# A change to a kernel

A Trainium2 kernel in raw Bass. Each change is traced through the code before it is run; then its result is given, and at the end why.

## The inputs

From the reference program:

~~~python
kernel_name = 'mk_adaln_d1_jaxref_r8_0be8da'
~~~

The reference program's inputs, by name, type and shape:

~~~text
L0_attn_x: float32 [8, 512, 128]
L0_attn_pre_norm_w: float32 [128]
L0_attn_conv_w: float32 [128, 1, 4]
L0_attn_conv_b: float32 [128]
L0_attn_w_a: float32 [128, 128]
L0_attn_w_i: float32 [128, 128]
L0_attn_w_v: float32 [128, 128]
L0_attn_out_proj_w: float32 [128, 128]
L0_attn_decay_bias: float32 [128]
L0_attn_ffn_norm_w: float32 [128]
L0_attn_w_gate_up: float32 [1024, 128]
L0_attn_w_down: float32 [128, 512]
L0_ffn_gamma: float32 [128]
L0_ffn_beta: float32 [128]
L0_ffn_Wr: float32 [128, 8]
L0_ffn_br: float32 [8]
L0_ffn_W1: float32 [8, 128, 512]
L0_ffn_b1: float32 [8, 512]
L0_ffn_W2: float32 [8, 512, 128]
L0_ffn_b2: float32 [8, 128]
L0_c: float32 [8, 128]
L0_wmod: float32 [128, 768]
~~~

## The kernel

This version passes the check below. Parts that the changes do not touch are left out, as marked.

~~~python
import math
from contextlib import ExitStack
import concourse.bass as bass
from concourse import mybir
F32 = mybir.dt.float32
BF16 = mybir.dt.bfloat16
U32 = mybir.dt.uint32
I32 = mybir.dt.int32
ALU = mybir.AluOpType
ACT = mybir.ActivationFunctionType
AX_X = mybir.AxisListType.X
P = 128
CHUNK = 64
TAPS = 4
TOP = 2
WAYS = 2
RING = 8
Y_RING = 4
LN_EPS = 1e-5
RMS_EPS = 1e-6
A_MIN = 1e-10
LOG_A_MIN = math.log(A_MIN)
OM_MIN = 1e-8
GATE_MIN = 0.25
SA, CA, GA, SB, CB, GB = range(6)
RES, TMP, SCR, CONV, AA, II, OM, LL, CD, EE = range(10)
F_RES, F_TMP, F_SILU, F_XN, F_IN, F_ACT = 0, 1, 2, 4, 5, 6
F_XNT = F_ACT + 3
LN_AT = (0, 2, 2)
def layer_kernel(nc, x, cT, wmod, conv_w, conv_b, pre_w, w_aT, w_iT, w_vT, out_wT, decay_b, ffn_w, w_guT, w_dT,
                 gamma, beta, w_r, b_r, w1, b1_by_feature, w2, b2, ident, scan_mask, iota, partition_id, out):
    B, T, D = x.shape
    E, _, F = w1.shape
    NT = T // P
    TT = B * NT
    G = B // WAYS
    FC = F // P
    GC = w_guT.shape[1] // P // 2
    NC = T // CHUNK
    HALVES = 2
    HT, HB = TT // HALVES, B // HALVES
    HS = -(-((TOP * HT * P + E * (P - 1)) // P) // RING) * RING
    ST = HALVES * HS
    HQ, QN = HS // RING, ST // RING
    assert QN - HQ - 1 >= HB
    mods_dram = nc.dram_tensor("mods_scratch", [B, 6 * D], F32, kind="Internal").ap()
    shift_dram = nc.dram_tensor("shift_scratch", [1, E * D], F32, kind="Internal").ap()
    xn_dram = nc.dram_tensor("xn_scratch", [TT * P, D], F32, kind="Internal").ap()
    y_dram = [nc.dram_tensor(f"y_scratch{h}", [HS * P, D], F32, kind="Internal").ap() for h in range(HALVES)]
    with ExitStack() as ctx:
        def sb(name, shape, dt=F32):
            return ctx.enter_context(nc.sbuf_tensor(name, shape, dt))
        def sem(name):
            return ctx.enter_context(nc.semaphore(name))
        def sems(name, n):
            return [sem(f"{name}{i}") for i in range(n)]
        banks = [ctx.enter_context(nc.psum_tensor(f"bank{i}", [P, 512], F32)) for i in range(8)]
        xs = sb("xs", [P, B, NT, D])
        mods = sb("mods", [P, B, 6, D])
# ... lines 60 to 77 left out
        work = [sb(f"mixer{p}", [P, 10, T]) for p in range(WAYS)] + [sb(f"ffn{p}", [P, 10, T]) for p in range(WAYS)]
        mix_buf, ffn_buf = work[:WAYS], work[WAYS:]
# ... lines 80 to 86 left out
        sumsq = [sb(f"sumsq{p}", [P, NT]) for p in range(3 * WAYS)]
        end_in = [sb(f"end_in{p}", [P, NC]) for p in range(WAYS)]
        state = [sb(f"state{p}", [P, NC + 1]) for p in range(WAYS)]
        probs = sb("probs", [P, TT, E])
        row_max, row_sum = sb("row_max", [P, TT]), sb("row_sum", [P, TT])
        best = sb("best", [P, TT, 8])
        best_at = sb("best_at", [P, TT, 8], U32)
        at_f = sb("at_f", [P, TOP, TT])
        count_bf = sb("count_bf", [P, TT, E], BF16)
        before = sb("before", [P, P], BF16)
        ones_bf = sb("ones_bf", [P, P], BF16)
# ... lines 98 to 101 left out
        pos_f, pos = sb("pos_f", [P, TOP, TT]), sb("pos", [P, TOP, TT], U32)
# ... lines 103 to 105 left out
        zeros_bf = sb("zeros_bf", [P, 2 * HS], BF16)
        token_f, token_of = sb("token_f", [P, ST]), sb("token_of", [P, ST], U32)
        expert_of = sb("expert_of", [1, ST], U32)
        x_at = sb("x_at", [P, 2, RING // 2], U32)
        y_at = sb("y_at", [P, 3, TOP * NT], U32)
        def flat(w, a, n, rows=P):
            return work[w][0:rows, a:a + -(-n // T), :].rearrange("p a t -> p (a t)")[:, 0:n]
        wmod_sb = flat(3, CD, 6 * D)
# ... lines 114 to 124 left out
        hot_slot = flat(3, 0, TOP * TT * P // 2).bitcast(BF16).rearrange("p (k t s) -> p k t s", k=TOP, t=TT)
        hot_tile = flat(2, 4, TOP * TT * HS // 2).bitcast(BF16).rearrange("p (k t s) -> p k t s", k=TOP, t=TT)
        token_part = flat(0, 0, TOP * TT * HS).bitcast(BF16).rearrange("p (k t a s) -> p k t a s", k=TOP, t=TT, a=2)
        x_slots = [work[1][:, 8 + r // 4, (r % 4) * D:(r % 4 + 1) * D] for r in range(RING)]
        xT_sb = [work[0][:, 4 + r, 0:P] for r in range(2)]
        w1_now = [work[0][:, 6 + r, :] for r in range(2)]
        hT_sb = [work[0][:, 8 + r, :] for r in range(2)]
        y_sb = [work[3][:, r, 0:D] for r in range(Y_RING)]
        y_got = [[work[2][:, 2 + 2 * h + k, :] for k in range(TOP)] for h in range(3)]
        mixed = [work[3][:, 4 + h, :] for h in range(3)]
        x_loaded, mods_loaded, xn_free = sems("x_loaded", WAYS), sems("mods_loaded", WAYS), sems("xn_free", WAYS)
        cond_loaded, small_loaded, mixer_w_loaded = sem("cond_loaded"), sem("small_loaded"), sem("mixer_w_loaded")
        ffn_w_loaded, expert_w_loaded, rows_loaded = sem("ffn_w_loaded"), sem("expert_w_loaded"), sem("rows_loaded")
# ... lines 138 to 159 left out
        h2_ready, h2_free, base_ready, xn_ready = (sem(n) for n in ("h2_ready", "h2_free", "base_ready", "xn_ready"))
        xnT_mm, xnT_copied, router_mm = sem("xnT_mm"), sem("xnT_copied"), sem("router_mm")
        logits_ready, biased, max_ready, shifted, exp_ready = (
            sem(n) for n in ("logits_ready", "biased", "max_ready", "shifted", "exp_ready"))
# ... lines 164 to 169 left out
        hot_ready, table_full, tokens_ready = sem("hot_ready"), sem("table_full"), sem("tokens_ready")
        x_at_ready = sem("x_at_ready")
        x_gathered, y_stored = sems("x_gathered", RING), sems("y_stored", Y_RING)
        xT_mm, xT_copied, w1_placed, hT_mm, hT_ready, y_mm, y_ready = (
            sem(n) for n in ("xT_mm", "xT_copied", "w1_placed", "hT_mm", "hT_ready", "y_mm", "y_ready"))
        pos_at_ready, y_gathered, out_stored = (sems(n, 3) for n in ("pos_at_ready", "y_gathered", "out_stored"))
        mix_first, mix_both, mix_gated, out_ready = (
            sems(n, 3) for n in ("mix_first", "mix_both", "mix_gated", "out_ready"))
        block = ctx.enter_context(nc.Block())
        DOWN_BANK = (0, 4)
        hr_buf = [buf[:, TMP] for buf in mix_buf]
        def ways(g):
            return () if g is None else range(WAYS)
        def seq(g, p):
            return g * WAYS + p + 1
        def in_rounds(eng, round_of):
            round_of(0, None, None)
            round_of(1, 0, None)
            with eng.Fori(2, G) as g:
                round_of(g, g - 1, g - 2)
            round_of(None, G - 1, G - 2)
            round_of(None, None, G - 1)
        def x_of(g, p):
            return xs[:, bass.ds(g * WAYS + p, 1)].rearrange("p b n d -> p (b n) d")
        def wait_apart(eng, settled, count, s, value):
            if not isinstance(value, int):
                value = eng.to_reg(value)
            eng.wait_ge(settled, count)
            eng.wait_ge(s, value)
        def after_first(s, n):
            return not isinstance(s, int) or s >= n
        def tiles(ap):
            return ap.rearrange("p (n d) -> p n d", d=D)
        def each_tile(row, n=NT):
            return row.unsqueeze(1).to_broadcast([P, n, row.shape[-1]])
        @block.sync
        def _(sp):
# ... lines 207 to 236 left out
            with sp.Fori(0, G) as g:
                for p in range(WAYS):
                    sp.wait_ge(xn_ready, seq(g, p))
                    sp.dma_start(xn_dram[bass.ds((g * WAYS + p) * T, T)].rearrange("(n p) d -> p n d", p=P),
                                 tiles(ffn_buf[p][:, F_XN])).then_inc(xn_free[p], 16)
            sp.wait_ge(xg_ready, B)
            sp.dma_start(b2_small, b2).then_inc(b2_loaded, 16)
# ... lines 244 to 246 left out
            sp.dma_start(shift_rows[:].rearrange("p e d -> p (e d)"),
                         shift_dram.to_broadcast([P, E * D])).then_inc(shift_loaded, 16)
            def store_y(half, q):
                for r in range(RING):
                    sp.wait_ge(y_ready, q * RING + r + 1)
                    sp.dma_start(y_dram[half][bass.ds((q * RING + r - half * HS) * P, P)],
                                 y_sb[r % Y_RING]).then_inc(y_stored[r % Y_RING], 16)
            def store_out(buf, b, use):
                sp.wait_ge(out_ready[buf], use + 1)
                sp.dma_start(out[bass.ds(b, 1)].rearrange("b t d -> (b t) d").rearrange("(n p) d -> p n d", p=P),
                             tiles(mixed[buf])).then_inc(out_stored[buf], 16)
            with sp.Fori(0, HQ) as q:
                store_y(0, q)
            store_y(1, HQ)
            with sp.Fori(HQ + 1, QN) as q:
                store_y(1, q)
                store_out(0, q - HQ - 1, q - HQ - 1)
            with sp.Fori(0, HB // 2) as pair:
                for h in range(2):
                    store_out(1 + h, HB + pair * 2 + h, pair)
            sp.wait_ge(out_stored[0], 16 * HB)
            for h in range(2):
                sp.wait_ge(out_stored[1 + h], 16 * (HB // 2))
        @block.tensor
        def _(pe):
            pe.wait_ge(cond_act, 1)
            pe.wait_ge(cond_loaded, 32)
            for h in range(2):
                pe.matmul(banks[h][0:B, 0:3 * D], cT_sb[:], wmod_sb[:, h * 3 * D:(h + 1) * 3 * D],
                          start=True, stop=True).then_inc(mods_mm, 1)
            pe.wait_ge(small_loaded, 16 * 7)
            pe.wait_ge(mixer_w_loaded, 16 * 4)
            pe.wait_ge(mods_step, 2)
            def turn(src, bank, done):
                for n in range(NT):
                    mm = pe.transpose(banks[bank][:, n * P:(n + 1) * P], src[:, n * P:(n + 1) * P], ident_sb[:])
                mm.then_inc(done, 1)
            def gate_up(g, chunks):
                for p in ways(g):
                    for c in range(GC):
                        if p * GC + c not in chunks:
                            continue
                        pe.wait_ge(hnT_copied, seq(g, p))
                        if p or c >= 2:
                            pe.wait_ge(act_ready, (g * WAYS + p) * GC + c - 1)
                        pe.matmul(banks[4 + 2 * (c % 2)][:], wgu_sb[:, c], turned[p][:],
                                  start=True, stop=True).then_inc(gate_mm, 1)
                        pe.matmul(banks[5 + 2 * (c % 2)][:], wgu_sb[:, GC + c], turned[p][:],
                                  start=True, stop=True).then_inc(up_mm, 1)
            def down(g, p):
                if g is not None:
                    pe.wait_ge(act_ready, (g * WAYS + p) * GC + GC)
                    for n in range(NT):
                        for c in range(GC):
                            mm = pe.matmul(banks[DOWN_BANK[p]][:, n * P:(n + 1) * P],
                                           ffn_buf[p][:, F_ACT + c, n * P:(n + 1) * P],
                                           wd_sb[:, c], start=(c == 0), stop=(c == GC - 1))
                    mm.then_inc(down_mm, 1)
            def turn_group(g, srcs, ready, done, copied):
                for p in ways(g):
                    pe.wait_ge(ready, seq(g, p))
                    if p:
                        pe.wait_ge(copied, seq(g, p - 1))
                    turn(srcs[p], 0, done)
# ... lines 311 to 359 left out
            pe.wait_ge(expert_w_loaded, 32)
            pe.wait_ge(logits_ready, G)
            for e in range(E):
                half, at = divmod(e * D, 512)
# ... lines 364 to 370 left out
            counts = count_bf[:].rearrange("p t e -> p (t e)")
            pe.matmul(banks[0][:, 0:TT * E], before[:], counts, start=True, stop=True)
            pe.matmul(banks[1][:, 0:TT * E], ones_bf[:], counts, start=True, stop=True).then_inc(ranks_mm, 1)
            pe.wait_ge(logits_ready, G)
            for h in range(HALVES):
                table = banks[2 + h][:, 0:2 * HS]
                pe.matmul(table, ones_bf[:], zeros_bf[:], start=True, stop=False)
                for k in range(TOP):
                    pe.wait_ge(hot_ready, h * TOP + k + 1)
                    with pe.Fori(0, HT // 8) as t8:
                        for m in range(8):
                            at = h * HT + t8 * 8 + m
                            pe.matmul(table, hot_slot[:, k, bass.ds(at, 1)].rearrange("p t s -> p (t s)"),
                                      token_part[:, k, bass.ds(at, 1)].rearrange("p t a s -> p (t a s)"),
                                      start=False, stop=False)
                pe.matmul(table, ones_bf[:], zeros_bf[:], start=False, stop=True).then_inc(table_full, 1)
            pe.wait_ge(experts_ready, 1)
            pe.wait_ge(shift_ready, 1)
            def turn_x(q, r):
                s = q * RING + r
                pe.wait_ge(x_gathered[r], q * 16 + 16)
                if after_first(s, 2):
                    pe.wait_ge(xT_copied, s - 1)
                pe.transpose(banks[4 + r % 2][:, 0:P], x_slots[r], ident_sb[:]).then_inc(xT_mm, 1)
            def expert(s):
                return pe.value_load(expert_of[0:1, bass.ds(s, 1)], min_val=0, max_val=E - 1)
            def first(q, r):
                s = q * RING + r
                pe.wait_ge(xT_copied, s + 1)
                pe.wait_ge(w1_placed, s + 1)
                if after_first(s, 2):
                    pe.wait_ge(hT_ready, s - 1)
                for c in range(FC):
                    mm = pe.matmul(banks[r % 2][:, c * P:(c + 1) * P], w1_now[r % 2][:, c * P:(c + 1) * P],
                                   xT_sb[r % 2], start=True, stop=True)
                mm.then_inc(hT_mm, 1)
            def second(q, r):
                s = q * RING + r
                e = expert(s)
                pe.wait_ge(hT_ready, s + 1)
                if after_first(s, 2):
                    pe.wait_ge(y_ready, s - 1)
                for c in range(FC):
                    mm = pe.matmul(banks[6 + r % 2][:, 0:D], hT_sb[r % 2][:, c * P:(c + 1) * P],
                                   w2_sb[:, bass.ds(e, 1), c].rearrange("p e d -> p (e d)"),
                                   start=(c == 0), stop=(c == FC - 1))
                mm.then_inc(y_mm, 1)
            stages = (turn_x, first, second)
            for s in range(RING):
                for lag, stage in enumerate(stages):
                    if s >= lag:
                        stage(*divmod(s - lag, RING))
            with pe.Fori(1, QN) as q:
                for r in range(RING):
                    for lag, stage in enumerate(stages):
                        stage(q if r >= lag else q - 1, (r - lag) % RING)
# ... lines 427 to 438 left out
            def mean_square(g, k, src, ready):
                for p in ways(g):
                    act.wait_ge(ready, seq(g, p))
                    for n in range(NT):
                        ins = nc.scalar.activation(tiles(mix_buf[p][:, (TMP, EE)[k]])[:, n], tiles(src[p])[:, n], ACT.Square,
                                                   scale=D ** -0.5, accum_out=sumsq[k * WAYS + p][:, n:n + 1])
                    ins.then_inc(rms_sum[k], 1)
            def over_rms(g, k, src, done):
                for p in ways(g):
                    act.wait_ge(rms_rstd[k], seq(g, p))
                    for n in range(NT):
                        ins = nc.scalar.activation(tiles(hr_buf[p])[:, n], tiles(src[p])[:, n], ACT.Copy,
                                                   scale=rstd[k * WAYS + p][:, n:n + 1])
                    ins.then_inc(done, 1)
            def silu(g, chunks):
                for p in ways(g):
                    for c in range(GC):
                        if p * GC + c not in chunks:
                            continue
                        act.wait_ge(gate_mm, (g * WAYS + p) * GC + c + 1)
                        if c >= 2:
                            act.wait_ge(act_ready, (g * WAYS + p) * GC + c - 1)
                        nc.scalar.activation(ffn_buf[p][:, F_SILU + c % 2], banks[4 + 2 * (c % 2)][:],
                                             ACT.Silu).then_inc(silu_ready, 1)
# ... lines 463 to 521 left out
            def copy_x(q, r):
                act.wait_ge(xT_mm, q * RING + r + 1)
                nc.scalar.copy(xT_sb[r % 2], banks[4 + r % 2][:, 0:P]).then_inc(xT_copied, 1)
            def relu_h(q, r):
                s = q * RING + r
                e = act.value_load(expert_of[0:1, bass.ds(s, 1)], min_val=0, max_val=E - 1)
                act.wait_ge(hT_mm, s + 1)
                for c in range(FC):
                    at = slice(c * P, (c + 1) * P)
                    ins = nc.scalar.activation(hT_sb[r % 2][:, at], banks[r % 2][:, at], ACT.Relu,
                                               bias=b1_cols[:, bass.ds(e, 1), c])
                ins.then_inc(hT_ready, 1)
# ... lines 534 to 544 left out
        def _(dve):
# ... lines 546 to 548 left out
            for p in range(WAYS):
                nc.vector.memset(padded[p][:, 0:TAPS - 1], 0.0).then_inc(pads_zero, 1)
                nc.vector.memset(state[p][:, 0:1], 0.0).then_inc(pads_zero, 1)
                nc.vector.memset(ffn_buf[p][:, F_XN, 0:1], 0.0).then_inc(xn_free[p], 16)
                nc.vector.memset(ffn_buf[p][:, F_RES, 0:1], 0.0).then_inc(h2_free, 1)
            dve.wait_ge(mods_step, 2)
            for row in (CA, CB):
                m = mods_small[:, row * D:(row + 1) * D]
# ... lines 557 to 587 left out
            def centred(g, k, src, dst, row_scale):
                for p in ways(g):
                    dve.wait_ge(ln_mv[k], seq(g, p))
                    for n in range(NT):
                        ins = nc.vector.scalar_tensor_tensor(
                            out=tiles(dst(p))[:, n], in0=src(p)[:, n], scalar=mv[LN_AT[k] * WAYS + p][:, n, 0:1],
                            in1=row_scale(p), op0=ALU.subtract, op1=ALU.mult)
                    ins.then_inc(xhat[k], 1)
            def shifted_rows(g, k, dst, row_shift):
                for p in ways(g):
                    dve.wait_ge(ln_rstd[k], seq(g, p))
                    dve.wait_ge(xhat[k], seq(g, p))
                    for n in range(NT):
                        h = tiles(dst(p))[:, n]
                        ins = nc.vector.scalar_tensor_tensor(
                            out=h, in0=h, scalar=rstd[LN_AT[k] * WAYS + p][:, n:n + 1], in1=row_shift(p),
                            op0=ALU.mult, op1=ALU.add)
                    ins.then_inc((h_ready, h2_ready, xn_ready)[k], 1)
            def row(g, p, k):
                return mods[:, bass.ds(g * WAYS + p, 1), k].rearrange("p b d -> p (b d)")
            def gated(g, chunks):
                for p in ways(g):
                    for c in range(GC):
                        if p * GC + c not in chunks:
                            continue
                        dve.wait_ge(silu_ready, (g * WAYS + p) * GC + c + 1)
                        dve.wait_ge(up_mm, (g * WAYS + p) * GC + c + 1)
                        nc.vector.tensor_tensor(ffn_buf[p][:, F_ACT + c], banks[5 + 2 * (c % 2)][:],
                                                ffn_buf[p][:, F_SILU + c % 2], ALU.mult).then_inc(act_ready, 1)
            def feed_out(g, p):
                if g is None:
                    return
                part = tiles(ffn_buf[p][:, F_RES])
                dve.wait_ge(down_mm, seq(g, p))
                dve.wait_ge(h2_free, seq(g, p))
                nc.vector.tensor_tensor(part, tiles(banks[DOWN_BANK[p]][:]),
                                        mods[:, bass.ds(g * WAYS + p, 1), GA].to_broadcast([P, NT, D]),
                                        ALU.mult).then_inc(ffn_gated, 1)
                dve.wait_ge(xg_ready, seq(g, p))
                dve.wait_ge(ffn_gated, seq(g, p))
                nc.vector.tensor_tensor(x_of(g, p), x_of(g, p), part, ALU.add).then_inc(x1_ready, 1)
            def h0(p):
                return h_next[p][:]
            def h2(p):
                return ffn_buf[p][:, F_RES]
            def xn(p):
                return ffn_buf[p][:, F_XN]
# ... lines 635 to 746 left out
            def link(ins):
                steps[0] += 1
                ins.then_inc(dve_step, 1)
                dve.wait_ge(dve_step, steps[0])
# ... lines 751 to 800 left out
            def one_hots(h):
                at = slice(h * HT, (h + 1) * HT)
                for k in range(TOP):
                    nc.vector.tensor_tensor(hot_slot[:, k, at], iota_sb[:].unsqueeze(1).to_broadcast([P, HT, P]),
                                            low_f[:, k, at].unsqueeze(2).to_broadcast([P, HT, P]), ALU.is_equal)
                    link(nc.vector.tensor_tensor(hot_tile[:, k, at],
                                                 iota_sb[:, 0:HS].unsqueeze(1).to_broadcast([P, HT, HS]),
                                                 high_f[:, k, at].unsqueeze(2).to_broadcast([P, HT, HS]), ALU.is_equal))
                    nc.vector.tensor_scalar(token_part[:, k, at, 0], hot_tile[:, k, at], part_sb[:], None, ALU.mult)
                    nc.vector.tensor_tensor(token_part[:, k, at, 1], hot_tile[:, k, at],
                                            tile_no[:, at].unsqueeze(2).to_broadcast([P, HT, HS]),
                                            ALU.mult).then_inc(hot_ready, 1)
            def tokens(h):
                at = slice(h * HS, (h + 1) * HS)
                dve.wait_ge(table_full, h + 1)
                link(nc.vector.tensor_scalar(token_f[:, at], banks[2 + h][:, HS:2 * HS], float(P), None, ALU.mult))
                nc.vector.tensor_tensor(token_of[:, at], banks[2 + h][:, 0:HS], token_f[:, at],
                                        ALU.add).then_inc(tokens_ready, 1)
            one_hots(0)
            dve.wait_ge(shift_mm, 1)
            dve.wait_ge(b2_loaded, 16)
            for half in range(E * D // 512):
                link(nc.vector.tensor_tensor(csum[:, half * 512:(half + 1) * 512], banks[4 + half][0:1, :],
                                             b2_small[:, half * 512:(half + 1) * 512], ALU.add))
            link(nc.vector.tensor_reduce(ctot, csum.rearrange("p (e d) -> p d e", d=D), AX_X, ALU.add))
            link(nc.vector.tensor_tensor(csum, b2_small, csum, ALU.subtract))
            nc.vector.tensor_tensor(csum.rearrange("p (e d) -> p e d", d=D), csum.rearrange("p (e d) -> p e d", d=D),
                                    ctot.unsqueeze(1).to_broadcast([1, E, D]), ALU.add).then_inc(shift_ready, 1)
            tokens(0)
            one_hots(1)
            tokens(1)
            dve.wait_ge(shift_loaded, 16)
            def expert(s):
                return dve.value_load(expert_of[0:1, bass.ds(s, 1)], min_val=0, max_val=E - 1)
            def place_w1(q, r):
                s = q * RING + r
                e = expert(s)
                if after_first(s, 2):
                    dve.wait_ge(hT_mm, s - 1)
                nc.vector.tensor_copy(w1_now[r % 2],
                                      w1_sb[:, bass.ds(e, 1)].rearrange("p e f -> p (e f)")).then_inc(w1_placed, 1)
            def add_shift(q, r):
                s = q * RING + r
                e = expert(s)
                dve.wait_ge(y_mm, s + 1)
                if after_first(s, Y_RING):
                    dve.wait_ge(y_stored[r % Y_RING], (q * (RING // Y_RING) + r // Y_RING) * 16)
                nc.vector.tensor_tensor(y_sb[r % Y_RING], banks[6 + r % 2][:, 0:D],
                                        shift_rows[:, bass.ds(e, 1)].rearrange("p e d -> p (e d)"),
                                        ALU.add).then_inc(y_ready, 1)
            def weigh_first(buf, b, use):
                dve.wait_ge(y_gathered[buf], (use + 1) * (TOP * NT * 16))
                if after_first(use, 1):
                    dve.wait_ge(out_stored[buf], use * 16)
                for n in range(NT):
                    ins = nc.vector.tensor_scalar(tiles(mixed[buf])[:, n], tiles(y_got[buf][0])[:, n],
                                                  best[:, bass.ds(b * NT + n, 1), 0], None, ALU.mult)
                ins.then_inc(mix_first[buf], 1)
            def add_second(buf, b, use):
                dve.wait_ge(mix_first[buf], use + 1)
                for n in range(NT):
                    ins = nc.vector.scalar_tensor_tensor(
                        out=tiles(mixed[buf])[:, n], in0=tiles(y_got[buf][1])[:, n],
                        scalar=best[:, bass.ds(b * NT + n, 1), 1], in1=tiles(mixed[buf])[:, n], op0=ALU.mult,
                        op1=ALU.add)
                ins.then_inc(mix_both[buf], 1)
            def gate(buf, b, use):
                dve.wait_ge(mix_both[buf], use + 1)
                nc.vector.tensor_tensor(tiles(mixed[buf]), tiles(mixed[buf]),
                                        mods[:, bass.ds(b, 1), GB].to_broadcast([P, NT, D]),
                                        ALU.mult).then_inc(mix_gated[buf], 1)
            def add_base(buf, b, use):
                dve.wait_ge(mix_gated[buf], use + 1)
                nc.vector.tensor_tensor(tiles(mixed[buf]), tiles(mixed[buf]),
                                        xs[:, bass.ds(b, 1)].rearrange("p b n d -> p (b n) d"),
                                        ALU.add).then_inc(out_ready[buf], 1)
            mix_steps = (weigh_first, add_second, gate, add_base)
            def ring_pass(q, mixes):
                for r in range(RING):
                    place_w1(q, r)
                    if after_first(q * RING + r, 2):
                        add_shift(q if r >= 2 else q - 1, (r - 2) % RING)
                    if mixes and r % 2:
                        mix_steps[r // 2](0, q - HQ - 1, q - HQ - 1)
            ring_pass(0, False)
            with dve.Fori(1, HQ + 1) as q:
                ring_pass(q, False)
            ring_pass(HQ + 1, True)
            with dve.Fori(HQ + 2, QN) as q:
                ring_pass(q, True)
            for r in range(RING - 2, RING):
                add_shift(QN - 1, r)
            def mix_pair(pair):
                for h in range(2):
                    for step in mix_steps:
                        step(1 + h, HB + pair * 2 + h, pair)
            mix_pair(0)
            with dve.Fori(1, HB // 2) as pair:
                mix_pair(pair)
        @block.gpsimd
        def _(pool):
            pool.wait_ge(consts_set, 1)
            def inverse_root(g, part, src, eps, start, mid, done):
                for p in ways(g):
                    at = part * WAYS + p
                    pool.wait_ge(start, seq(g, p))
                    nc.gpsimd.tensor_tensor(var_eps[at][:], src[at], eps[:], ALU.add).then_inc(mid, 1)
                for p in ways(g):
                    at = part * WAYS + p
                    pool.wait_ge(mid, seq(g, p))
                    nc.gpsimd.tensor_tensor(rstd[at][:], var_eps[at][:], neg_half[:], ALU.pow).then_inc(done, 1)
            def layer_norm(g, k):
                inverse_root(g, LN_AT[k], [m[:, :, 1] for m in mv], ln_eps, ln_mv[k], ln_var[k], ln_rstd[k])
            def rms_norm(g, k):
                inverse_root(g, k, [m[:] for m in sumsq], rms_eps, rms_sum[k], rms_var[k], rms_rstd[k])
            def row(g, p, k):
                return mods[:, bass.ds(g * WAYS + p, 1), k].to_broadcast([P, NT, D])
            def round_of(n, a, b):
# ... lines 919 to 937 left out
                for p in ways(b):
                    wait_apart(pool, consts_set, 1, h2_free, seq(b, p) + WAYS)
                    nc.gpsimd.tensor_tensor(x_of(b, p), x_of(b, p), tiles(ffn_buf[p][:, F_TMP]),
                                            ALU.add).then_inc(base_ready, 1)
                for p in ways(a):
                    pool.wait_ge(x2_ready, seq(a, p))
                    nc.gpsimd.tensor_tensor(tiles(mix_buf[p][:, II]), tiles(ffn_buf[p][:, F_IN]), row(a, p, GA),
                                            ALU.mult).then_inc(x2_gated, 1)
                for p in ways(a):
                    wait_apart(pool, consts_set, 1, x2_gated, seq(a, p))
                    nc.gpsimd.tensor_tensor(x_of(a, p), x_of(a, p), tiles(mix_buf[p][:, II]),
                                            ALU.add).then_inc(xg_ready, 1)
            in_rounds(pool, round_of)
            half = RING // 2
            pool.wait_ge(tokens_ready, 1)
            for p in range(WAYS):
                pool.wait_ge(xn_free[p], 16 * (G + 1))
            def gather_x(q):
                for h in range(2):
                    at = x_at[:, h]
                    if after_first(q, 1):
                        for r in range(half):
                            pool.wait_ge(x_gathered[h * half + r], q * 16)
                        pool.wait_ge(xT_mm, (q - 1) * RING + (h + 1) * half)
                    nc.gpsimd.tensor_copy(at, token_of[:, bass.ds(q * RING + h * half, half)]).then_inc(x_at_ready, 1)
                    wait_apart(pool, tokens_ready, 1, x_at_ready, q * 2 + h + 1)
                    for r in range(half):
                        pool.indirect_dma_start(
                            x_slots[h * half + r], None, xn_dram,
                            bass.IndirectOffsetOnAxis(ap=at[:, r:r + 1], axis=0)).then_inc(x_gathered[h * half + r], 16)
            def gather_y(half, buf, b, use):
                at = y_at[:, buf]
                if after_first(use, 1):
                    pool.wait_ge(mix_both[buf], use)
                nc.gpsimd.tensor_copy(at.rearrange("p (k n) -> p k n", k=TOP),
                                      pos[:, :, bass.ds(b * NT, NT)]).then_inc(pos_at_ready[buf], 1)
                wait_apart(pool, tokens_ready, 1, pos_at_ready[buf], use + 1)
                for k in range(TOP):
                    for n in range(NT):
                        pool.indirect_dma_start(
                            tiles(y_got[buf][k])[:, n], None, y_dram[half],
                            bass.IndirectOffsetOnAxis(ap=at[:, k * NT + n:k * NT + n + 1], axis=0)
                        ).then_inc(y_gathered[buf], 16)
            gather_x(0)
            pool.wait_ge(tokens_ready, 2)
            with pool.Fori(1, HQ + 1) as q:
                gather_x(q)
            gather_x(HQ + 1)
            for r in range(Y_RING):
                pool.wait_ge(y_stored[r], (HS // Y_RING) * 16)
            gather_y(0, 0, 0, 0)
            with pool.Fori(HQ + 2, QN) as q:
                gather_x(q)
                gather_y(0, 0, q - HQ - 1, q - HQ - 1)
            for r in range(Y_RING):
                pool.wait_ge(y_stored[r], (ST // Y_RING) * 16)
            for h in range(2):
                gather_y(1, 1 + h, HB + h, 0)
            with pool.Fori(1, HB // 2) as pair:
                for h in range(2):
                    gather_y(1, 1 + h, HB + pair * 2 + h, pair)
def kernel(**inputs):
    import numpy as _np
    import concourse.bacc as _bacc
    from concourse.bass_utils import run_bass_kernel_spmd as _run
    def a(name):
        return _np.asarray(inputs["L0_" + name])
    def rows(v, n):
        return v.reshape(n, -1)
    w1, w2, b1 = a("ffn_W1"), a("ffn_W2"), a("ffn_b1")
    E, D, F = w1.shape
    T = a("attn_x").shape[1]
    arrays = {
        "x": a("attn_x"),
        "cT": a("c").T,
        "wmod": a("wmod"),
        "conv_w": a("attn_conv_w")[:, 0, :],
        "conv_b": rows(a("attn_conv_b"), D),
        "pre_w": rows(a("attn_pre_norm_w"), D),
        "w_aT": a("attn_w_a").T,
        "w_iT": a("attn_w_i").T,
        "w_vT": a("attn_w_v").T,
        "out_wT": a("attn_out_proj_w").T,
        "decay_b": rows(a("attn_decay_bias"), D),
        "ffn_w": rows(a("attn_ffn_norm_w"), D),
        "w_guT": a("attn_w_gate_up").T,
        "w_dT": a("attn_w_down").T.reshape(-1, P, D).transpose(1, 0, 2),
        "gamma": rows(a("ffn_gamma"), 1),
        "beta": rows(a("ffn_beta"), 1),
        "w_r": a("ffn_Wr"),
        "b_r": rows(a("ffn_br"), 1),
        "w1": w1,
        "b1_by_feature": b1.reshape(E, F // P, P).transpose(2, 0, 1),
        "w2": w2.reshape(E, F // P, P, D).transpose(2, 0, 1, 3),
        "b2": rows(a("ffn_b2"), 1),
        "ident": _np.eye(P, dtype=_np.float32),
        "scan_mask": (_np.arange(T) % CHUNK != 0).astype(_np.float32).reshape(1, T),
        "iota": _np.arange(P, dtype=_np.float32).reshape(1, P),
        "partition_id": _np.arange(P, dtype=_np.float32).reshape(P, 1),
    }
    nc = _bacc.Bacc("TRN2", target_bir_lowering=False, num_devices=1)
    given, aps = {}, {}
    for name, v in arrays.items():
        v = _np.ascontiguousarray(v)
        given[f"in_{name}"] = v
        aps[name] = nc.dram_tensor(f"in_{name}", v.shape, mybir.dt.from_np(v.dtype), kind="ExternalInput").ap()
    shape = a("attn_x").shape
    aps["out"] = nc.dram_tensor("out_0", shape, F32, kind="ExternalOutput").ap()
    layer_kernel(nc, **aps)
    r = _run(nc, [given], core_ids=[0])
    return r.results[0]["out_0"]
~~~

## The check

Each version is built for the chip and then run in the instruction-level simulator with its race detector on. The run must end, and the outputs must be finite and agree with the reference within bounds. A version can fail by a data race, a semaphore race, a deadlock, NaN or inf, wrong values, a read of memory that it has not written, or a refusal by the build. The simulator fills memory that was never written with NaN and refuses most reads of bytes that still belong to an earlier tile.

## Change 1, to the kernel above

~~~diff
--- before.py
+++ after.py
@@ -42,7 +42,7 @@
     HS = -(-((TOP * HT * P + E * (P - 1)) // P) // RING) * RING
     ST = HALVES * HS
     HQ, QN = HS // RING, ST // RING
-    assert QN - HQ - 1 >= HB
+    assert QN - HQ - 1 == HB
     mods_dram = nc.dram_tensor("mods_scratch", [B, 6 * D], F32, kind="Internal").ap()
     shift_dram = nc.dram_tensor("shift_scratch", [1, E * D], F32, kind="Internal").ap()
     xn_dram = nc.dram_tensor("xn_scratch", [TT * P, D], F32, kind="Internal").ap()
@@ -87,6 +87,7 @@
         sumsq = [sb(f"sumsq{p}", [P, NT]) for p in range(3 * WAYS)]
         end_in = [sb(f"end_in{p}", [P, NC]) for p in range(WAYS)]
         state = [sb(f"state{p}", [P, NC + 1]) for p in range(WAYS)]
+        at_start = sb("at_start", [P, WAYS, 4])
         probs = sb("probs", [P, TT, E])
         row_max, row_sum = sb("row_max", [P, TT]), sb("row_sum", [P, TT])
         best = sb("best", [P, TT, 8])
@@ -107,7 +108,7 @@
         token_f, token_of = sb("token_f", [P, ST]), sb("token_of", [P, ST], U32)
         expert_of = sb("expert_of", [1, ST], U32)
         x_at = sb("x_at", [P, 2, RING // 2], U32)
-        y_at = sb("y_at", [P, 3, TOP * NT], U32)
+        y_at = sb("y_at", [P, 2, TOP * NT], U32)
         def flat(w, a, n, rows=P):
             return work[w][0:rows, a:a + -(-n // T), :].rearrange("p a t -> p (a t)")[:, 0:n]
         wmod_sb = flat(3, CD, 6 * D)
@@ -126,12 +127,12 @@
         hot_tile = flat(2, 4, TOP * TT * HS // 2).bitcast(BF16).rearrange("p (k t s) -> p k t s", k=TOP, t=TT)
         token_part = flat(0, 0, TOP * TT * HS).bitcast(BF16).rearrange("p (k t a s) -> p k t a s", k=TOP, t=TT, a=2)
         x_slots = [work[1][:, 8 + r // 4, (r % 4) * D:(r % 4 + 1) * D] for r in range(RING)]
-        xT_sb = [work[0][:, 4 + r, 0:P] for r in range(2)]
+        xT_sb = [work[1][:, 5, r * P:(r + 1) * P] for r in range(2)]
         w1_now = [work[0][:, 6 + r, :] for r in range(2)]
         hT_sb = [work[0][:, 8 + r, :] for r in range(2)]
-        y_sb = [work[3][:, r, 0:D] for r in range(Y_RING)]
-        y_got = [[work[2][:, 2 + 2 * h + k, :] for k in range(TOP)] for h in range(3)]
-        mixed = [work[3][:, 4 + h, :] for h in range(3)]
+        y_sb = [work[3][:, 6 + r, 0:D] for r in range(Y_RING)]
+        y_got = [[work[2][:, 2 + 2 * h + k, :] for k in range(TOP)] for h in range(2)]
+        mixed = [work[3][:, 4 + h, :] for h in range(2)]
         x_loaded, mods_loaded, xn_free = sems("x_loaded", WAYS), sems("mods_loaded", WAYS), sems("xn_free", WAYS)
         cond_loaded, small_loaded, mixer_w_loaded = sem("cond_loaded"), sem("small_loaded"), sem("mixer_w_loaded")
         ffn_w_loaded, expert_w_loaded, rows_loaded = sem("ffn_w_loaded"), sem("expert_w_loaded"), sem("rows_loaded")
@@ -172,9 +173,9 @@
         x_gathered, y_stored = sems("x_gathered", RING), sems("y_stored", Y_RING)
         xT_mm, xT_copied, w1_placed, hT_mm, hT_ready, y_mm, y_ready = (
             sem(n) for n in ("xT_mm", "xT_copied", "w1_placed", "hT_mm", "hT_ready", "y_mm", "y_ready"))
-        pos_at_ready, y_gathered, out_stored = (sems(n, 3) for n in ("pos_at_ready", "y_gathered", "out_stored"))
+        pos_at_ready, y_gathered, out_stored = (sems(n, 2) for n in ("pos_at_ready", "y_gathered", "out_stored"))
         mix_first, mix_both, mix_gated, out_ready = (
-            sems(n, 3) for n in ("mix_first", "mix_both", "mix_gated", "out_ready"))
+            sems(n, 2) for n in ("mix_first", "mix_both", "mix_gated", "out_ready"))
         block = ctx.enter_context(nc.Block())
         DOWN_BANK = (0, 4)
         hr_buf = [buf[:, TMP] for buf in mix_buf]
@@ -251,22 +252,23 @@
                     sp.wait_ge(y_ready, q * RING + r + 1)
                     sp.dma_start(y_dram[half][bass.ds((q * RING + r - half * HS) * P, P)],
                                  y_sb[r % Y_RING]).then_inc(y_stored[r % Y_RING], 16)
-            def store_out(buf, b, use):
-                sp.wait_ge(out_ready[buf], use + 1)
+            def store_out(i, h):
+                b = i * 2 + h
+                sp.wait_ge(out_ready[h], i + 1)
                 sp.dma_start(out[bass.ds(b, 1)].rearrange("b t d -> (b t) d").rearrange("(n p) d -> p n d", p=P),
-                             tiles(mixed[buf])).then_inc(out_stored[buf], 16)
+                             tiles(mixed[h])).then_inc(out_stored[h], 16)
             with sp.Fori(0, HQ) as q:
                 store_y(0, q)
             store_y(1, HQ)
-            with sp.Fori(HQ + 1, QN) as q:
-                store_y(1, q)
-                store_out(0, q - HQ - 1, q - HQ - 1)
-            with sp.Fori(0, HB // 2) as pair:
+            with sp.Fori(0, HB // 2) as i:
                 for h in range(2):
-                    store_out(1 + h, HB + pair * 2 + h, pair)
-            sp.wait_ge(out_stored[0], 16 * HB)
+                    store_y(1, HQ + 1 + i * 2 + h)
+                    store_out(i, h)
+            with sp.Fori(HB // 2, B // 2) as i:
+                for h in range(2):
+                    store_out(i, h)
             for h in range(2):
-                sp.wait_ge(out_stored[1 + h], 16 * (HB // 2))
+                sp.wait_ge(out_stored[h], 16 * (B // 2 + 1))
         @block.tensor
         def _(pe):
             pe.wait_ge(cond_act, 1)
@@ -371,19 +373,20 @@
             counts = count_bf[:].rearrange("p t e -> p (t e)")
             pe.matmul(banks[0][:, 0:TT * E], before[:], counts, start=True, stop=True)
             pe.matmul(banks[1][:, 0:TT * E], ones_bf[:], counts, start=True, stop=True).then_inc(ranks_mm, 1)
-            pe.wait_ge(logits_ready, G)
-            for h in range(HALVES):
-                table = banks[2 + h][:, 0:2 * HS]
-                pe.matmul(table, ones_bf[:], zeros_bf[:], start=True, stop=False)
+            def table(h):
+                to = banks[2 + h][:, 0:2 * HS]
+                pe.matmul(to, ones_bf[:], zeros_bf[:], start=True, stop=False)
                 for k in range(TOP):
                     pe.wait_ge(hot_ready, h * TOP + k + 1)
                     with pe.Fori(0, HT // 8) as t8:
                         for m in range(8):
                             at = h * HT + t8 * 8 + m
-                            pe.matmul(table, hot_slot[:, k, bass.ds(at, 1)].rearrange("p t s -> p (t s)"),
+                            pe.matmul(to, hot_slot[:, k, bass.ds(at, 1)].rearrange("p t s -> p (t s)"),
                                       token_part[:, k, bass.ds(at, 1)].rearrange("p t a s -> p (t a s)"),
                                       start=False, stop=False)
-                pe.matmul(table, ones_bf[:], zeros_bf[:], start=False, stop=True).then_inc(table_full, 1)
+                pe.matmul(to, ones_bf[:], zeros_bf[:], start=False, stop=True).then_inc(table_full, 1)
+            pe.wait_ge(logits_ready, G)
+            table(0)
             pe.wait_ge(experts_ready, 1)
             pe.wait_ge(shift_ready, 1)
             def turn_x(q, r):
@@ -420,6 +423,7 @@
                 for lag, stage in enumerate(stages):
                     if s >= lag:
                         stage(*divmod(s - lag, RING))
+            table(1)
             with pe.Fori(1, QN) as q:
                 for r in range(RING):
                     for lag, stage in enumerate(stages):
@@ -549,8 +553,10 @@
             for p in range(WAYS):
                 nc.vector.memset(padded[p][:, 0:TAPS - 1], 0.0).then_inc(pads_zero, 1)
                 nc.vector.memset(state[p][:, 0:1], 0.0).then_inc(pads_zero, 1)
-                nc.vector.memset(ffn_buf[p][:, F_XN, 0:1], 0.0).then_inc(xn_free[p], 16)
-                nc.vector.memset(ffn_buf[p][:, F_RES, 0:1], 0.0).then_inc(h2_free, 1)
+                nc.vector.memset(at_start[:, p, 0:1], 0.0).then_inc(out_stored[p], 16)
+                nc.vector.memset(at_start[:, p, 1:2], 0.0).then_inc(mix_both[p], 1)
+                nc.vector.memset(at_start[:, p, 2:3], 0.0).then_inc(xn_free[p], 16)
+                nc.vector.memset(at_start[:, p, 3:4], 0.0).then_inc(h2_free, 1)
             dve.wait_ge(mods_step, 2)
             for row in (CA, CB):
                 m = mods_small[:, row * D:(row + 1) * D]
@@ -817,6 +823,8 @@
                 nc.vector.tensor_tensor(token_of[:, at], banks[2 + h][:, 0:HS], token_f[:, at],
                                         ALU.add).then_inc(tokens_ready, 1)
             one_hots(0)
+            one_hots(1)
+            tokens(0)
             dve.wait_ge(shift_mm, 1)
             dve.wait_ge(b2_loaded, 16)
             for half in range(E * D // 512):
@@ -826,9 +834,6 @@
             link(nc.vector.tensor_tensor(csum, b2_small, csum, ALU.subtract))
             nc.vector.tensor_tensor(csum.rearrange("p (e d) -> p e d", d=D), csum.rearrange("p (e d) -> p e d", d=D),
                                     ctot.unsqueeze(1).to_broadcast([1, E, D]), ALU.add).then_inc(shift_ready, 1)
-            tokens(0)
-            one_hots(1)
-            tokens(1)
             dve.wait_ge(shift_loaded, 16)
             def expert(s):
                 return dve.value_load(expert_of[0:1, bass.ds(s, 1)], min_val=0, max_val=E - 1)
@@ -848,55 +853,54 @@
                 nc.vector.tensor_tensor(y_sb[r % Y_RING], banks[6 + r % 2][:, 0:D],
                                         shift_rows[:, bass.ds(e, 1)].rearrange("p e d -> p (e d)"),
                                         ALU.add).then_inc(y_ready, 1)
-            def weigh_first(buf, b, use):
-                dve.wait_ge(y_gathered[buf], (use + 1) * (TOP * NT * 16))
-                if after_first(use, 1):
-                    dve.wait_ge(out_stored[buf], use * 16)
+            def weigh_first(i, h):
+                b = i * 2 + h
+                dve.wait_ge(y_gathered[h], (i + 1) * (TOP * NT * 16))
+                dve.wait_ge(out_stored[h], (i + 1) * 16)
                 for n in range(NT):
-                    ins = nc.vector.tensor_scalar(tiles(mixed[buf])[:, n], tiles(y_got[buf][0])[:, n],
+                    ins = nc.vector.tensor_scalar(tiles(mixed[h])[:, n], tiles(y_got[h][0])[:, n],
                                                   best[:, bass.ds(b * NT + n, 1), 0], None, ALU.mult)
-                ins.then_inc(mix_first[buf], 1)
-            def add_second(buf, b, use):
-                dve.wait_ge(mix_first[buf], use + 1)
+                ins.then_inc(mix_first[h], 1)
+            def add_second(i, h):
+                b = i * 2 + h
+                dve.wait_ge(mix_first[h], i + 1)
                 for n in range(NT):
                     ins = nc.vector.scalar_tensor_tensor(
-                        out=tiles(mixed[buf])[:, n], in0=tiles(y_got[buf][1])[:, n],
-                        scalar=best[:, bass.ds(b * NT + n, 1), 1], in1=tiles(mixed[buf])[:, n], op0=ALU.mult,
+                        out=tiles(mixed[h])[:, n], in0=tiles(y_got[h][1])[:, n],
+                        scalar=best[:, bass.ds(b * NT + n, 1), 1], in1=tiles(mixed[h])[:, n], op0=ALU.mult,
                         op1=ALU.add)
-                ins.then_inc(mix_both[buf], 1)
-            def gate(buf, b, use):
-                dve.wait_ge(mix_both[buf], use + 1)
-                nc.vector.tensor_tensor(tiles(mixed[buf]), tiles(mixed[buf]),
-                                        mods[:, bass.ds(b, 1), GB].to_broadcast([P, NT, D]),
-                                        ALU.mult).then_inc(mix_gated[buf], 1)
-            def add_base(buf, b, use):
-                dve.wait_ge(mix_gated[buf], use + 1)
-                nc.vector.tensor_tensor(tiles(mixed[buf]), tiles(mixed[buf]),
-                                        xs[:, bass.ds(b, 1)].rearrange("p b n d -> p (b n) d"),
-                                        ALU.add).then_inc(out_ready[buf], 1)
+                ins.then_inc(mix_both[h], 1)
+            def gate(i, h):
+                dve.wait_ge(mix_both[h], i + 2)
+                nc.vector.tensor_tensor(tiles(mixed[h]), tiles(mixed[h]),
+                                        mods[:, bass.ds(i * 2 + h, 1), GB].to_broadcast([P, NT, D]),
+                                        ALU.mult).then_inc(mix_gated[h], 1)
+            def add_base(i, h):
+                dve.wait_ge(mix_gated[h], i + 1)
+                nc.vector.tensor_tensor(tiles(mixed[h]), tiles(mixed[h]),
+                                        xs[:, bass.ds(i * 2 + h, 1)].rearrange("p b n d -> p (b n) d"),
+                                        ALU.add).then_inc(out_ready[h], 1)
             mix_steps = (weigh_first, add_second, gate, add_base)
-            def ring_pass(q, mixes):
+            def ring_pass(q, mixing=None):
                 for r in range(RING):
                     place_w1(q, r)
                     if after_first(q * RING + r, 2):
                         add_shift(q if r >= 2 else q - 1, (r - 2) % RING)
-                    if mixes and r % 2:
-                        mix_steps[r // 2](0, q - HQ - 1, q - HQ - 1)
-            ring_pass(0, False)
+                    if mixing and r >= RING - len(mix_steps):
+                        mix_steps[r - RING + len(mix_steps)](*mixing)
+            ring_pass(0)
+            tokens(1)
             with dve.Fori(1, HQ + 1) as q:
-                ring_pass(q, False)
-            ring_pass(HQ + 1, True)
-            with dve.Fori(HQ + 2, QN) as q:
-                ring_pass(q, True)
+                ring_pass(q)
+            with dve.Fori(0, HB // 2) as i:
+                for h in range(2):
+                    ring_pass(HQ + 1 + i * 2 + h, (i, h))
             for r in range(RING - 2, RING):
                 add_shift(QN - 1, r)
-            def mix_pair(pair):
+            with dve.Fori(HB // 2, B // 2) as i:
                 for h in range(2):
                     for step in mix_steps:
-                        step(1 + h, HB + pair * 2 + h, pair)
-            mix_pair(0)
-            with dve.Fori(1, HB // 2) as pair:
-                mix_pair(pair)
+                        step(i, h)
         @block.gpsimd
         def _(pool):
             pool.wait_ge(consts_set, 1)
@@ -952,50 +956,49 @@
             pool.wait_ge(tokens_ready, 1)
             for p in range(WAYS):
                 pool.wait_ge(xn_free[p], 16 * (G + 1))
-            def gather_x(q):
-                for h in range(2):
-                    at = x_at[:, h]
-                    if after_first(q, 1):
-                        for r in range(half):
-                            pool.wait_ge(x_gathered[h * half + r], q * 16)
-                        pool.wait_ge(xT_mm, (q - 1) * RING + (h + 1) * half)
-                    nc.gpsimd.tensor_copy(at, token_of[:, bass.ds(q * RING + h * half, half)]).then_inc(x_at_ready, 1)
-                    wait_apart(pool, tokens_ready, 1, x_at_ready, q * 2 + h + 1)
+            def gather_x(q, h):
+                at = x_at[:, h]
+                if after_first(q, 1):
                     for r in range(half):
-                        pool.indirect_dma_start(
-                            x_slots[h * half + r], None, xn_dram,
-                            bass.IndirectOffsetOnAxis(ap=at[:, r:r + 1], axis=0)).then_inc(x_gathered[h * half + r], 16)
-            def gather_y(half, buf, b, use):
-                at = y_at[:, buf]
-                if after_first(use, 1):
-                    pool.wait_ge(mix_both[buf], use)
-                nc.gpsimd.tensor_copy(at.rearrange("p (k n) -> p k n", k=TOP),
-                                      pos[:, :, bass.ds(b * NT, NT)]).then_inc(pos_at_ready[buf], 1)
-                wait_apart(pool, tokens_ready, 1, pos_at_ready[buf], use + 1)
-                for k in range(TOP):
-                    for n in range(NT):
-                        pool.indirect_dma_start(
-                            tiles(y_got[buf][k])[:, n], None, y_dram[half],
-                            bass.IndirectOffsetOnAxis(ap=at[:, k * NT + n:k * NT + n + 1], axis=0)
-                        ).then_inc(y_gathered[buf], 16)
-            gather_x(0)
+                        pool.wait_ge(x_gathered[h * half + r], q * 16)
+                    pool.wait_ge(xT_mm, (q - 1) * RING + (h + 1) * half)
+                nc.gpsimd.tensor_copy(at, token_of[:, bass.ds(q * RING + h * half, half)]).then_inc(x_at_ready, 1)
+                wait_apart(pool, tokens_ready, 1, x_at_ready, q * 2 + h + 1)
+                for r in range(half):
+                    pool.indirect_dma_start(
+                        x_slots[h * half + r], None, xn_dram,
+                        bass.IndirectOffsetOnAxis(ap=at[:, r:r + 1], axis=0)).then_inc(x_gathered[h * half + r], 16)
+            def gather_y(half_no, i, h, k):
+                at = y_at[:, h]
+                if k == 0:
+                    pool.wait_ge(mix_both[h], i + 1)
+                    nc.gpsimd.tensor_copy(at.rearrange("p (k n) -> p k n", k=TOP),
+                                          pos[:, :, bass.ds((i * 2 + h) * NT, NT)]).then_inc(pos_at_ready[h], 1)
+                    wait_apart(pool, tokens_ready, 1, pos_at_ready[h], i + 1)
+                for n in range(NT):
+                    pool.indirect_dma_start(
+                        tiles(y_got[h][k])[:, n], None, y_dram[half_no],
+                        bass.IndirectOffsetOnAxis(ap=at[:, k * NT + n:k * NT + n + 1], axis=0)
+                    ).then_inc(y_gathered[h], 16)
+            for h in range(2):
+                gather_x(0, h)
             pool.wait_ge(tokens_ready, 2)
             with pool.Fori(1, HQ + 1) as q:
-                gather_x(q)
-            gather_x(HQ + 1)
+                for h in range(2):
+                    gather_x(q, h)
             for r in range(Y_RING):
                 pool.wait_ge(y_stored[r], (HS // Y_RING) * 16)
-            gather_y(0, 0, 0, 0)
-            with pool.Fori(HQ + 2, QN) as q:
-                gather_x(q)
-                gather_y(0, 0, q - HQ - 1, q - HQ - 1)
+            with pool.Fori(0, HB // 2) as i:
+                for h in range(2):
+                    for k in range(TOP):
+                        gather_x(HQ + 1 + i * 2 + h, k)
+                        gather_y(0, i, h, k)
             for r in range(Y_RING):
                 pool.wait_ge(y_stored[r], (ST // Y_RING) * 16)
-            for h in range(2):
-                gather_y(1, 1 + h, HB + h, 0)
-            with pool.Fori(1, HB // 2) as pair:
+            with pool.Fori(HB // 2, B // 2) as i:
                 for h in range(2):
-                    gather_y(1, 1 + h, HB + pair * 2 + h, pair)
+                    for k in range(TOP):
+                        gather_y(1, i, h, k)
 def kernel(**inputs):
     import numpy as _np
     import concourse.bacc as _bacc
~~~

### Trace

1. The hunks, in order.
 - The assert on `QN - HQ - 1` becomes an equality with `HB`.
 - `at_start` [P, WAYS, 4] is added.
 - `y_at` goes from 3 buffers to 2.
 - `xT_sb` moves from `work[0]` rows 4, 5 to `work[1]` row 5. `y_sb` moves from `work[3]` rows 0..3 to rows 6..9. `y_got` and `mixed` go to 2 buffers.
 - Seven semaphore families go from 3 to 2.
 - `store_out(i, h)` and SP's loops are rewritten.
 - On PE, `table(h)` is split: `table(0)` stays, and `table(1)` follows the first eight slots.
 - On DVE, start increments go through `at_start`; `one_hots(1)` and `tokens(0)` come earlier, `tokens(1)` comes after `ring_pass(0)`, and the mix steps are re-timed.
 - On Pool, `gather_x(q, h)` and `gather_y(half_no, i, h, k)` interleave.

2. Sizes. A 512-column bank is filled from a T-wide `turned[p]`, so T = 512 and NT = 4. `tiles` gives NT pieces of D in a T row, so D = 128. `hot_slot` takes `TOP * TT * P // 2` floats in `work[3]`, which has 10 rows of 512. B = 16 would need 16 rows and B = 12 would need 12, so neither fits. B = 10 gives an odd HB, which the pair loops cannot cover. B = 4 would make the old `Fori(1, HB // 2)` and `Fori(2, G)` empty. B = 8 is the working reading: TT = 32, HT = 16, HB = 4, G = 4. With E = 4 or 8, HS = 40, so HQ = 5 and QN = 10; the new assert reads 4 == 4.

3. Start increments. `out_stored[p]` starts at 16 and the wait is `(i + 1) * 16`: use 0 needs 16, use 3 needs 64, which is the start plus three stores. SP's end wait is 16 * 5 = 80, the start plus four stores. `mix_both` starts at 1; `gather_y` needs i + 1 and `gate` needs i + 2. The counts agree. `at_start` is written and read by nobody, and its memsets touch disjoint columns.

4. Could the loops deadlock? Pool issues x for q = 0..5, then waits for `y_stored` at 40/4*16 = 160. Slots 38 and 39 are added in `ring_pass(5)`, which needs only those gathers. Then Pool takes q = 6 with batch 0, q = 7 with batch 1, q = 8 with batch 2; batch 2 needs `mix_both[0]` at 2, from `ring_pass(6)`. SP stores slots 48..55 for q = 6 before output 0; slots 54 and 55 are added early in `ring_pass(7)`, whose first waits are on older stores. After the last pass, q = 9, the second loop runs i = 2, 3. No cycle appears.

5. Order around the tables. DVE runs `one_hots(0)`, `one_hots(1)`, `tokens(0)`, so `hot_ready` reaches 4 without PE's second table. PE runs `table(0)`, which needs 1 and 2. `tokens(0)` waits for `table_full` 1. `tokens(1)` waits for 2, which `table(1)` gives after the prologue; `ring_pass(0)` needs only the prologue's products. This closes as progress. The lines that set `experts_ready` and fill `expert_of` are left out. Banks: table 1 is bank 3, while the slot stages use 0, 1 and 4..7, so there is no shared bank.

6. What must now stay intact while slots 0..7 run? `table(1)` reads half 1 of `token_part` and `hot_slot`. `token_part` takes 64 * 40 = 2560 floats, rows 0..4 of `work[0]`. The new `xT_sb` is outside it, and `w1_now` and `hT_sb` are rows 6..9. `x_slots` are `work[1]` rows 8, 9, clear of row 5. These are separate.

7. Does `y_sb` overlap `hot_slot`? `hot_slot` takes 2 * 32 * 128 / 2 = 4096 floats, rows 0..7 of `work[3]`. One tile is 128 bf16 = 64 floats, so 8 tiles fill a row. For k = 0, half 1 is rows 2, 3. For k = 1, tiles 0..15 are rows 4, 5 and tiles 16..31 are rows 6, 7. `y_sb[r % Y_RING]` is `work[3][:, 6 + r, 0:D]`: `y_sb[0]` is row 6, columns 0..127, i.e. k = 1 tiles 16 and 17; `y_sb[1]` is row 7, i.e. tiles 24 and 25. Both lie in what `table(1)` reads. Rows 8 and 9 do not.

8. When are they written? In `ring_pass(0)`, r = 2..7 calls `add_shift` for slots 0..5. Slots 0 and 4 write `y_sb[0]`; slots 1 and 5 write `y_sb[1]`. PE's prologue ends with `turn_x(0, 7)`, `first(0, 6)`, `second(0, 5)`, then `table(1)`. `second(0, 5)` waits `y_ready` at s - 1 = 4, so slots 0..3 are certainly written before `table(1)`: the one-hots of four tiles are already gone.

9. Are slots 4 and 5 ordered against `table(1)`? Slot 4's add waits for `y_mm` 5 and `y_stored[0]` 16, neither of which follows `table(1)`. PE's latest waits tied to DVE are `w1_placed` 7, incremented by `place_w1(0, 6)` just before slot 4's add in DVE order, and `y_ready` 4. Inside `table(1)` the only waits are `hot_ready` 3 and 4, met long before. So DVE's writes of rows 6 and 7 for slots 4 and 5 and PE's reads of `hot_slot[:, 1, 16]`, 17, 24 and 25 have no semaphore between them. The Trainium skill's architecture page says that engines run in parallel and synchronize only through semaphores. The access pair is a race on any timing.

10. Consequence for values. fp32 results read as bf16 pairs would feed the half-1 token table, giving bad or NaN token numbers and wild gather offsets in later passes. `tokens(1)` and the gathers that use them come after these matmuls, so this follows the unordered pair, though a NaN product in PSUM could appear at the same matmul.

11. Other overlaps. `mixed` rows 4, 5 hold half-0 one-hots of k = 1, consumed by `table(0)`, and are first written in q = 6. `y_got` in `work[2]` rows 2..5 meets `hot_tile` rows 4..6, which only DVE reads, before `tokens(0)`; the gathers start after slots 0..39 are stored. These hold.

12. Weighing. Control flow and counts hold. The moved `y_sb` lands on live half-1 one-hots that the delayed `table(1)` still reads. The unordered DVE write for slots 4 and 5 against PE's read is independent of timing and is met at `table(1)`; corrupted tokens, NaN or out-of-range gathers come behind it. The forecast is a data race, with NaN or a bad index as the alternative report.

Verdict before the run: it fails with a data race (chance of passing: 4 in 100).

### Result

The version failed with a data race.

~~~text
RaceCondition: Single-core race (core 0)
READ(ffn1) without proper synchronization with prior op WRITE(ffn1) which is DVE instruction #724, but this READ is only synchronized with DVE instructions through #723.
Prior Instruction I-4993 : DVE TensorTensor out=[dt.float32@ffn1_set+3072:[[5120, 128], [1, 128]]] in=[dt.float32@bank6_set:[[512, 128], [1, 128]], dt.float32@shift_rows_set:R[DVE_tmp_4998][[1024, 128], [1, 128]]] op=AluOpType.add  update:S[y_ready]++1
Current Instruction I-1768 :  PE Matmult out=[dt.float32@bank3_set:[[512, 128], [1, 80]]] in=[dt.bfloat16@mixer0_set:R[PE_tmp_1758][[10240, 128], [1, 80]], dt.bfloat16@ffn1_set:R[PE_tmp_1766][[10240, 128], [1, 128]]] start_tensor_calc=False stop_tensor_calc=False tile_size=(128, 128) tile_position=(0, 0) 
~~~

## Trying a fix

Step 9 found this fault. `ffn1_set+3072` is `y_sb[0]`, row 6; DVE #724 fits slot 4's add, and I-1768 is `table(1)` filling `bank3`, synchronized only through #723. The repair can give all of `y_sb` bytes outside half 1; row 0 belongs to half 0.

~~~diff
--- before.py
+++ after.py
@@ -131,5 +131,5 @@
         w1_now = [work[0][:, 6 + r, :] for r in range(2)]
         hT_sb = [work[0][:, 8 + r, :] for r in range(2)]
-        y_sb = [work[3][:, 6 + r, 0:D] for r in range(Y_RING)]
+        y_sb = [work[3][:, 0, r * D:(r + 1) * D] for r in range(Y_RING)]
         y_got = [[work[2][:, 2 + 2 * h + k, :] for k in range(TOP)] for h in range(2)]
         mixed = [work[3][:, 4 + h, :] for h in range(2)]
~~~

Four slots of 128 columns fill row 0 of 512, which holds only half-0 one-hots of `k` = 0. `table(0)` reads those before any `y_mm` that an add awaits. `table(1)` keeps rows 2, 3, 6 and 7, and `mixed` keeps rows 4 and 5. The remaining risk is a left-out view: the earlier `one_hots(1)` or the moved `xT_sb` may meet one, a second fault hidden so far. The printed waits and counts favour a pass. Chance of passing: 84 in 100.

The patched version passed the check.

The pass confirms that row 0 frees `table(1)` from the adds, and that the forecast's hidden second fault did not show in the check; the patched version was not run on a chip. The patch cures the fault by layout, adds no wait, and keeps the late `table(1)` and two-buffer `mixed`. Moving `table(1)` back before the slot stages would be another place, at the cost of that part of the change.

## Why change 1 failed

Only semaphores order DVE against PE, as the Trainium skill's architecture page states. In the original kernel `tokens(1)`, waiting on `table_full` 2, preceded `ring_pass(0, False)`, which protected even `y_sb` in rows 0..3. A chip would be harmed: slots 0 and 1 are ordered before `table(1)` and already destroy one-hots that it then reads (not run).

The trace in hindsight. The forecast was right. Steps 7 to 9 decided it and hold. Step 4 is false in "whose first waits are on older stores": the first wait of `ring_pass(7)` is `dve.wait_ge(hT_mm, s - 1)`, with value 55. Nothing else hangs on it. Step 2 inferred B = 8 and HS = 40; the 80 columns in the message fit 2 * HS, and the 1024 stride of `shift_rows` gives E = 8. Step 5 left `expert_of` open, on left-out lines; the patched version passed with them as they are. The corrupt tokens of step 10 were not observed, since the check stopped at the race.

To carry over. When a change delays the reader of a buffer, or moves another buffer into the same storage, lay both out byte by byte and check that every writer that reuses the reader's bytes is ordered after the reader's last read. Here the delay alone would have been enough: the old `y_sb` rows 2 and 3 also hold half-1 one-hots.
